# A change to a kernel

A Trainium2 kernel in raw Bass. Each change is traced through the code before it is run; then its result is given, and at the end why.

## The inputs

The reference program's inputs, by name, type and shape:

~~~text
x: float32 [32, 56, 128]
ctx_1024: float32 [32, 1500, 128]
L0_attn_W_Q: float32 [16, 64, 128]
L0_attn_b_Q: float32 [16, 64]
L0_attn_W_K: float32 [16, 64, 128]
L0_attn_b_K: float32 [16, 64]
L0_attn_W_V: float32 [16, 64, 128]
L0_attn_b_V: float32 [16, 64]
L0_attn_W_O: float32 [16, 128, 64]
L0_attn_b_O: float32 [128]
L0_ffn_cn_w1: float32 [128, 128]
L0_ffn_cn_b1: float32 [128]
L0_ffn_cn_w2: float32 [128, 64]
L0_ffn_cn_b2: float32 [64]
L0_ffn_cn_w3: float32 [64, 32]
L0_ffn_cn_b3: float32 [32]
L0_ffn_cn_w4: float32 [32, 1]
L0_ffn_cn_b4: float32 [1]
L0_ffn_gc_w1: float32 [128, 64]
L0_ffn_gc_b1: float32 [64]
L0_ffn_gc_w2: float32 [64, 32]
L0_ffn_gc_b2: float32 [32]
L0_ffn_gc_w3: float32 [32, 1]
L0_ffn_gc_b3: float32 [1]
L0_ffn_adaptive_range: float32 [1]
L1_attn_conv_weight: float32 [128, 1, 4]
L1_attn_conv_bias: float32 [128]
L1_attn_Wr_w: float32 [128, 128]
L1_attn_Wr_b: float32 [128]
L1_attn_Wi_w: float32 [128, 128]
L1_attn_Wi_b: float32 [128]
L1_attn_log_a: float32 [128]
L1_attn_out_w: float32 [128, 128]
L1_attn_norm_w: float32 [128]
L1_xattn_Wq: float32 [128, 128]
L1_xattn_bq: float32 [128]
L1_xattn_Wk: float32 [128, 128]
L1_xattn_bk: float32 [128]
L1_xattn_Wv: float32 [128, 128]
L1_xattn_bv: float32 [128]
L1_xattn_Wo: float32 [128, 128]
L1_xattn_bo: float32 [128]
L1_ffn_classifier_weight: float32 [40, 128]
L1_ffn_e_score_correction_bias: float32 [40]
L1_ffn_gate_up_proj: float32 [40, 128, 128]
L1_ffn_down_proj: float32 [32, 128, 64]
L2_attn_Wq: float32 [128, 512]
L2_attn_Wk: float32 [128, 512]
L2_attn_Wv: float32 [128, 512]
L2_attn_Wo: float32 [512, 128]
L2_xattn_Wq: float32 [16, 128, 8]
L2_xattn_bq: float32 [16, 8]
L2_xattn_Wk: float32 [16, 128, 8]
L2_xattn_bk: float32 [16, 8]
L2_xattn_Wv: float32 [16, 128, 8]
L2_xattn_bv: float32 [16, 8]
L2_xattn_Wo: float32 [128, 128]
L2_xattn_bo: float32 [128]
L2_ffn_W1: float32 [8, 512, 128]
L2_ffn_W2: float32 [8, 128, 512]
L2_ffn_Wr: float32 [8, 128]
L3_attn_norm1_w: float32 [128]
L3_attn_norm2_w: float32 [128]
L3_attn_g_wq: float32 [128, 128]
L3_attn_g_kv_down: float32 [128, 32]
L3_attn_g_k_up: float32 [32, 32]
L3_attn_g_v_up: float32 [32, 32]
L3_attn_g_wo: float32 [128, 128]
L3_attn_l_wq: float32 [128, 128]
L3_attn_l_wk: float32 [128, 32]
L3_attn_l_wv: float32 [128, 32]
L3_attn_l_wo: float32 [128, 128]
L3_xattn_Wq: float32 [128, 128]
L3_xattn_bq: float32 [128]
L3_xattn_Wk: float32 [128, 128]
L3_xattn_bk: float32 [128]
L3_xattn_Wv: float32 [128, 128]
L3_xattn_bv: float32 [128]
L3_xattn_Wo: float32 [128, 128]
L3_xattn_bo: float32 [128]
L3_ffn_r1_w: float32 [64, 134]
L3_ffn_r1_b: float32 [64]
L3_ffn_r2_w: float32 [32, 64]
L3_ffn_w_up: float32 [32, 512, 128]
L3_ffn_w_down: float32 [32, 128, 256]
L3_ffn_a_up: float32 [16, 256, 128]
L3_ffn_a_down: float32 [16, 128, 128]
~~~

## The kernel

This version passes the check below. Parts that the changes do not touch are left out, as marked.

~~~python
from contextlib import ExitStack
import numpy as np
import concourse.bass as bass
from concourse import mybir
ALU = mybir.AluOpType
ACT = mybir.ActivationFunctionType
F32 = mybir.dt.float32
AX_X = mybir.AxisListType.X
P = 128
B = 32
S = 56
SP = 64
NP_ = B // 2
# ... lines 14 to 19 left out
CB = B // CH
CT = CB * S
CW = CB * SP
HX = 16
# ... lines 24 to 27 left out
    def __init__(self, engine, semaphore, done=0):
        self.engine, self.semaphore, self.done, self.n = engine, semaphore, done, 0
# ... lines 30 to 33 left out
class Chip:
    def __init__(self, nc, ctx, dram):
# ... lines 36 to 39 left out
        self.ps = ctx.enter_context(nc.psum_tensor("ps", [P, 8, 512], F32))
# ... lines 41 to 48 left out
        self.norm_sems = {k: ctx.enter_context(nc.semaphore("norm_" + k)) for k in ("centred", "squared", "power", "log", "inverse", "out")}
# ... lines 50 to 67 left out
def load_stage(chip, out):
    nc = chip.nc
    x_landed = chip.sem("x_landed")
    cleared = chip.sem("cleared")
    ident_cleared = chip.sem("ident_cleared")
    with nc.Block() as block:
        @block.sync
        def _(sp):
            sp.wait_ge(cleared, 1)
# ... lines 77 to 80 left out
        def _(dve):
            nc.vector.memset(chip.x[:], 0.0).then_inc(cleared, 1)
# ... lines 83 to 108 left out
class Norm:
    def __init__(self, chip, src, dst, centre, squares, roots, banks, weight=None):
        self.chip, self.nc, self.ps, self.s = chip, chip.nc, chip.ps, chip.norm_sems
# ... lines 112 to 123 left out
    def power(self, pe, c):
        pe.wait_ge(self.s["squared"], self.done + c + 1)
# ... lines 126 to 128 left out
    def square(self, act, c):
        if self.with_mean:
            act.wait_ge(self.s["centred"], self.done_centred + c + 1)
        self.nc.scalar.activation(self.by_batch(self.squares[c]), self.centred[c], ACT.Square).then_inc(self.s["squared"], 1)
# ... lines 133 to 148 left out
def normalise(chip, src, dst, centre, weight=None):
    nc = chip.nc
    tag = str(chip.norm_calls)
    with ExitStack() as own, nc.Block(no_gpsimd_drain=True) as block:
        sq = own.enter_context(nc.sbuf_tensor("norm_sq" + tag, [P, CH, CT], F32))
        root = own.enter_context(nc.sbuf_tensor("norm_root" + tag, [P, CH, CT], F32))
# ... lines 155 to 193 left out
def self_attention_0(chip):
    nc, ps, xn, x = chip.nc, chip.ps, chip.xn, chip.x
    DH = 64
    HJ = HX // 2
    GB, GC = 4, 4 * S
    GROUPS, TILES = B // GB, 8
    SCORES, VALUES, TURN = 2, 4, 6
# ... lines 201 to 207 left out
    with ExitStack() as own:
# ... lines 209 to 230 left out
        def wait(engine, semaphore, value):
            if value > 0:
                engine.wait_ge(semaphore, value)
# ... lines 234 to 243 left out
        def _(pe):
# ... lines 245 to 258 left out
            def make_values(n):
                if n == 0:
                    pe.wait_ge(bias_ready, 1)
                wait(pe, v_kept, n)
                for b in range(2):
                    for odd in range(2):
                        mm = nc.tensor.matmul(ps[64 * odd:64 * odd + 64, VALUES + b, :], xn[:, 2 * n + b, :], wv[:, 512 * odd:512 * odd + 512],
                                              start=True, stop=True)
                mm.then_inc(v_done, 1)
# ... lines 268 to 310 left out
            for n in range(-1, NP_):
# ... lines 312 to 321 left out
                if n + 1 < NP_:
                    make_values(n + 1)
            project_out(GROUPS - 1)
        @block.scalar
        def _(act):
# ... lines 327 to 341 left out
            def keep_values(n):
                act.wait_ge(v_done, n + 1)
                wait(act, mixed, n - 1)
                nc.scalar.copy(v[n % 2][:], ps[:, VALUES:VALUES + 2, :]).then_inc(v_kept, 1)
# ... lines 346 to 349 left out
            for n in range(-1, NP_):
# ... lines 351 to 355 left out
                if n + 1 < NP_:
                    exponentials(n + 1)
                    keep_values(n + 1)
# ... lines 359 to 420 left out
    nc, ps, xn, x = chip.nc, chip.ps, chip.xn, chip.x
# ... lines 422 to 434 left out
        def wait(engine, semaphore, value):
            if not isinstance(value, int) or value > 0:
                engine.wait_ge(semaphore, value)
# ... lines 438 to 556 left out
def coupled_twist(chip):
    nc, ps, xn, x = chip.nc, chip.ps, chip.xn, chip.x
    CYCLES = 3
    cleared, landed, ready = chip.sem("ct_cleared"), chip.sem("ct_landed"), chip.sem("ct_constants_ready")
# ... lines 561 to 565 left out
    with ExitStack() as own:
# ... lines 567 to 590 left out
        def _(sp):
            sp.wait_ge(cleared, 4)
# ... lines 593 to 640 left out
        def _(dve):
            for buffer in (weights, biases, cw4, gw3):
                nc.vector.memset(buffer[:], 0.0).then_inc(cleared, 1)
# ... lines 644 to 666 left out
def gated_recurrence(chip):
    nc, ps, xn, x = chip.nc, chip.ps, chip.xn, chip.x
# ... lines 669 to 674 left out
    h_ready, out_done, squared, power_done, root_kept, added = (
        chip.sem("gr_" + k) for k in ("h_ready", "out_done", "squared", "power_done", "root_kept", "added"))
    with ExitStack() as own:
# ... lines 678 to 693 left out
        def _(pe):
# ... lines 695 to 704 left out
            for c in range(CH):
                pe.wait_ge(squared, c + 1)
                nc.tensor.matmul(ps[:, 4 + c, :], chip.mean[:], work[:, CW * c:CW * c + CW], start=True, stop=True).then_inc(power_done, 1)
        @block.scalar
        def _(act):
# ... lines 710 to 726 left out
            for c in range(CH):
# ... lines 728 to 730 left out
                nc.scalar.activation(work[:, CW * c:CW * c + CW], out_sb[:, c, :], ACT.Square).then_inc(squared, 1)
# ... lines 732 to 797 left out
def cross_attention(chip, layer, scale):
    nc, ps, xn, x = chip.nc, chip.ps, chip.xn, chip.x
# ... lines 800 to 810 left out
    turned_done, exp_done, mixed, mixed_kept, folded, mix_kept = (
        chip.sem(tag + k) for k in ("turned_done", "exp_done", "mixed", "mixed_kept", "folded", "mix_kept"))
# ... lines 813 to 821 left out
    def wait(engine, semaphore, value):
        if value > 0:
            engine.wait_ge(semaphore, value)
    with ExitStack() as own:
# ... lines 826 to 838 left out
        nothing = sbuf("nothing", [P, KB])
# ... lines 840 to 923 left out
        def _(pe):
# ... lines 925 to 938 left out
            def make_values(i, r):
                if r == 0:
                    pe.wait_ge(rest_landed, 5 * 16)
                    if i == 0:
                        pe.wait_ge(lead_rest, 2)
                    wait(pe, k_kept, NB_ * (min(i + 2, B) - LEAD_KEYS))
                    wait(pe, mix_kept, i - 2)
                    wait(pe, added, (i - 2) // CB)
                else:
                    pe.wait_ge(v_kept, VR * i + r)
                for c in range(VC):
                    k = VC * r + c
                    mm = nc.tensor.matmul(ps[0:ROWS[k], TURNS, P * c:P * c + P], ctx_t[i % CONTEXTS][:, CHUNK[k]], wv[:], start=True, stop=True)
                mm.then_inc(v_done, 1)
# ... lines 953 to 963 left out
            def turn_tops(i, h):
                pe.wait_ge(tops_split, 2 * i + h + 1)
                wait(pe, mixed_kept, 2 * i + h - 1)
# ... lines 967 to 979 left out
            def mix_values(i, h):
                pe.wait_ge(exp_done, PR * i + HP_ * h + HP_)
                wait(pe, mixed_kept, 2 * i + h)
# ... lines 983 to 991 left out
            def fold(i):
                pe.wait_ge(mixed_kept, 2 * i + 2)
# ... lines 994 to 1023 left out
            def one_pass(i):
                for step in range(PR):
# ... lines 1026 to 1033 left out
                    if step in VALUE_STEPS and has(i + 1):
                        make_values(i + 1, VALUE_STEPS.index(step))
# ... lines 1036 to 1050 left out
        def _(act):
# ... lines 1052 to 1071 left out
            def keep_values(i, r):
                act.wait_ge(v_done, VR * i + r + 1)
                if i == 1 and r == 0:
                    act.wait_ge(values_filled, 2)
                nc.scalar.copy(values[i % 2][:, VC * r:VC * r + VC, 0:PR * (PF + 1)].rearrange("p c (j f) -> p c j f", f=PF + 1)[:, :, :, 0:PF],
                               ps[:, TURNS, :].rearrange("p (c j f) -> p c j f", c=VC, f=PF)).then_inc(v_kept, 1)
# ... lines 1078 to 1084 left out
            def keep_mixed(i, half):
                act.wait_ge(mixed, 2 * i + half + 1)
                nc.scalar.copy(quarters[i % 2][:, half].rearrange("p c s -> p (c s)"), ps[:, MIX, RW * half:RW * half + RW]).then_inc(mixed_kept, 1)
# ... lines 1088 to 1114 left out
            def one_pass(i):
                for step in range(PR):
# ... lines 1117 to 1130 left out
                    if step in VALUE_STEPS and has(i + 1):
                        keep_values(i + 1, VALUE_STEPS.index(step))
# ... lines 1133 to 1348 left out
    nc, ps, xn, x = chip.nc, chip.ps, chip.xn, chip.x
# ... lines 1350 to 1431 left out
    nc, ps, xn, x = chip.nc, chip.ps, chip.xn, chip.x
# ... lines 1433 to 1488 left out
    nc, ps, xn = chip.nc, chip.ps, chip.xn
# ... lines 1490 to 1523 left out
    nc, ps, xn, x = chip.nc, chip.ps, chip.xn, chip.x
# ... lines 1525 to 1657 left out
def mixture_3(chip):
    nc, ps, xn = chip.nc, chip.ps, chip.xn
# ... lines 1660 to 1666 left out
    sems = ("cleared landed tokens_turned tokens_kept stats_ready stats_turned stats_kept hidden_done hidden_kept squared rooted"
            " weights_turned weights_kept scores_ready scores_turned scores_kept chain rows_ready slots_ready slots_turned slots_kept stored")
    s = {k: chip.sem("m3_" + k) for k in sems.split()}
    with ExitStack() as kept, ExitStack() as own:
# ... lines 1671 to 1690 left out
        def _(sp):
            sp.wait_ge(s["cleared"], 4)
# ... lines 1693 to 1729 left out
        def _(act):
# ... lines 1731 to 1733 left out
            act.wait_ge(s["squared"], 1)
# ... lines 1735 to 1748 left out
        def _(dve):
            step = Step(dve, s["chain"])
            for buffer in (r1, r1s, r2, rb):
                nc.vector.memset(buffer[:], 0.0).then_inc(s["cleared"], 1)
# ... lines 1753 to 1765 left out
            nc.vector.tensor_reduce(stats[:, :, 1], by_token[:], AX_X, ALU.add).then_inc(s["squared"], 1)
# ... lines 1767 to 1798 left out
def linear_attention_2(chip):
    nc, ps, xn, x = chip.nc, chip.ps, chip.xn, chip.x
    DH, HG, HJ = 32, 4, HX // 4
    GB, GC = 4, 4 * S
    GROUPS = B // GB
    MIXING, VALUES, OUT, MADE = 4, 4, 5, 6
    sems = ("queries_landed values_landed out_landed masks_landed cleared made made_kept products_done lhs_done rhs_done mixing_done"
            " mixing_kept v_done v_kept mixed mixed_kept projected added")
    s = {k: chip.sem("la_" + k) for k in sems.split()}
    with ExitStack() as own:
        def sbuf(name, shape):
            return own.enter_context(nc.sbuf_tensor("la_" + name, shape, F32))
        wq, wk, wv = (sbuf(n, [P, HX * DH]) for n in ("wq", "wk", "wv"))
        wo = sbuf("wo", [P, HJ, P])
        left, right, decay = sbuf("left", [P, SP]), sbuf("right", [P, SP]), sbuf("decay", [P, SP])
        q, k = ([sbuf("%s%d" % (n, u), [P, HJ, GC]) for u in range(2)] for n in "qk")
        v = [sbuf("v%d" % u, [P, HX * DH]) for u in range(2)]
        lhs, rhs = ([sbuf("%s%d" % (n, u), [P, HG, 2 * HJ, S]) for u in range(2)] for n in ("lhs", "rhs"))
        mixing = sbuf("mixing", [P, 2, HX // 2, S])
        mixed = sbuf("mixed", [P, HJ, B, S])
        squares = [t[:, 2 * c:2 * c + 2].rearrange("p g a s -> p (g a s)")[:, 0:CT] for t in lhs for c in range(2)]
        roots = [t[:, 2 * c:2 * c + 2].rearrange("p g a s -> p (g a s)")[:, 0:CT] for t in rhs for c in range(2)]
        norm = Norm(chip, x, xn, True, squares, roots, (4, 5, 6, 7))
        products = ps[:, 0:HG, 0:CT].rearrange("p g (a s) -> p g a s", s=S)
        def wait(engine, name, value):
            if value > 0:
                engine.wait_ge(s[name], value)
        def projection(n):
            g = (n + 3) // 2 if n % 2 == 1 else (n + 2) // 2
            return (g, n % 2 == 1) if g < GROUPS else None
        def number(g, queries):
            return 2 * g + (not queries)
        block = own.enter_context(nc.Block(no_gpsimd_drain=True))
        @block.sync
        def _(sp):
            for dst, name, landed in ((wq, "L2_attn_Wq", "queries_landed"), (wk, "L2_attn_Wk", "queries_landed"), (wv, "L2_attn_Wv", "values_landed"),
                                      (left, "la_left", "masks_landed"), (right, "la_right", "masks_landed"), (decay, "la_decay", "masks_landed"),
                                      (wo, "L2_attn_Wo", "out_landed")):
                sp.dma_start(dst[:], chip.dram[name]).then_inc(s[landed], 16)
        @block.tensor
        def _(pe):
            def project(g, queries):
                wait(pe, "made_kept", number(g, queries))
                wait(pe, "mixed_kept", 2 * (g - 2) + 1 + (not queries))
                whole = wq if queries else wk
                for j in range(HJ):
                    mm = nc.tensor.matmul(ps[:, MADE + j // 2, GC * (j % 2):GC * (j % 2) + GC], whole[:, P * j:P * j + P], xn[:, GB * g:GB * g + GB, 0:S],
                                          start=True, stop=True)
                mm.then_inc(s["made"], 1)
            def make_products(n):
                g = n // 2
                pe.wait_ge(s["made_kept"], 2 * g + 2)
                if n == 0:
                    pe.wait_ge(s["cleared"], 1)
                wait(pe, "lhs_done", n)
                wait(pe, "rhs_done", n)
                for j in range(HJ):
                    for b in range(2):
                        cols = slice(S * (2 * (n % 2) + b), S * (2 * (n % 2) + b) + S)
                        for head in range(HG):
                            r = slice(DH * head, DH * head + DH)
                            for twice in range(2):
                                mm = nc.tensor.matmul(ps[64 * twice:64 * twice + S, head, S * (HJ * b + j):S * (HJ * b + j) + S], k[g % 2][r, j, cols],
                                                      q[g % 2][r, j, cols], start=True, stop=True)
                mm.then_inc(s["products_done"], 1)
            def mix_masked(n):
                pe.wait_ge(s["rhs_done"], n + 1)
                pe.wait_ge(s["lhs_done"], n + 1)
                pe.wait_ge(s["v_kept"], n + 1)
                wait(pe, "added", (n - 1) // 4)
                for h in range(HX):
                    for b in range(2):
                        at = HJ * b + h // HG
                        mm = nc.tensor.matmul(ps[64 * b:64 * b + S, MIXING + h // 8, S * (h % 8):S * (h % 8) + S], lhs[n % 2][:, h % HG, at, :],
                                              rhs[n % 2][:, h % HG, at, :], start=True, stop=True)
                mm.then_inc(s["mixing_done"], 1)
            def make_values(n):
                wait(pe, "mixing_kept", n)
                for b in range(2):
                    mm = nc.tensor.matmul(ps[64 * b:64 * b + 64, VALUES, :], xn[:, 2 * n + b, :], wv[:], start=True, stop=True)
# ... lines 1879 to 1884 stand in the diff
                    for head in range(HG):
                        for b in range(2):
                            h, r = HG * j + head, slice(64 * b, 64 * b + S)
                            mm = nc.tensor.matmul(ps[DH * head:DH * head + DH, MADE + b, S * j:S * j + S], v[n % 2][r, DH * h:DH * h + DH],
                                                  mixing[r, h // 8, h % 8, :], start=True, stop=True)
                mm.then_inc(s["mixed"], 1)
            def project_out(c):
                pe.wait_ge(s["mixed_kept"], 4 * c + 4)
                wait(pe, "mixing_kept", min(4 * c + 5, NP_))
                for j in range(HJ):
                    mm = nc.tensor.matmul(ps[:, OUT, 0:CT], wo[:, j, :], mixed[:, j, CB * c:CB * c + CB, :], start=(j == 0), stop=(j == HJ - 1))
                mm.then_inc(s["projected"], 1)
            for c in range(CH):
                norm.centre(pe, c)
            for c in range(CH):
                norm.power(pe, c)
            pe.wait_ge(s["queries_landed"], 2 * 16)
            norm.wait_scaled(pe, 0)
            norm.wait_scaled(pe, 3)
            project(0, True)
            project(0, False)
            pe.wait_ge(s["values_landed"], 16)
            for n in range(-1, NP_):
                if n + 1 < NP_:
                    make_products(n + 1)
                if n >= 0:
                    mix_masked(n)
# ... lines 1912 to 1921 stand in the diff
                    project_out(n // 4 - 1)
            project_out(CH - 1)
        @block.scalar
        def _(act):
            def keep_made(g, queries):
                wait(act, "products_done", 2 * (g - 1))
                act.wait_ge(s["made"], number(g, queries) + 1)
                nc.scalar.copy((q if queries else k)[g % 2].rearrange("p (a h) c -> p a (h c)", h=2), ps[:, MADE:MADE + 2, 0:2 * GC]).then_inc(s["made_kept"], 1)
            def keep_values(n):
                act.wait_ge(s["v_done"], n + 1)
                wait(act, "mixed", n - 1)
                nc.scalar.copy(v[n % 2][:], ps[:, VALUES, :]).then_inc(s["v_kept"], 1)
            def keep_mixed(n):
                act.wait_ge(s["mixed"], n + 1)
                nc.scalar.copy(mixed[:, :, 2 * n:2 * n + 2, :].rearrange("p j b s -> p b j s"),
                               ps[:, MADE:MADE + 2, 0:GC].rearrange("p b (j s) -> p b j s", s=S)).then_inc(s["mixed_kept"], 1)
            nc.scalar.preload_act_table_set("natural_log")
            for c in range(CH):
                norm.square(act, c)
            for c in range(CH):
                norm.log(act, c)
            for c in range(CH):
                norm.inverse(act, c)
            keep_made(0, True)
            keep_made(0, False)
            for n in range(-1, NP_):
# ... lines 1948 to 1957 stand in the diff
                pool.sem_clear(semaphore)
        @block.vector
        def _(dve):
            def mask(n, goal, table, done):
                dve.wait_ge(s["products_done"], n + 1)
                wait(dve, "mixing_done", n - 1)
                nc.vector.tensor_tensor(goal[n % 2][:], products, spread(spread(table[:, 0:S], 1, 2 * HJ), 1, HG), ALU.mult).then_inc(s[done], 1)
            def keep_mixing(n):
                dve.wait_ge(s["mixing_done"], n + 1)
                wait(dve, "mixed", n)
                nc.vector.tensor_tensor(mixing[:], ps[:, MIXING:MIXING + 2, 0:CT].rearrange("p k (h s) -> p k h s", s=S),
                                        spread(spread(decay[:, 0:S], 1, HX // 2), 1, 2), ALU.mult).then_inc(s["mixing_kept"], 1)
            def add(c):
                goal = x[:, CB * c:CB * c + CB, 0:S]
                dve.wait_ge(s["projected"], c + 1)
                nc.vector.tensor_tensor(goal, goal, norm.by_batch(ps[:, OUT, 0:CT]), ALU.add).then_inc(s["added"], 1)
            for c in range(CH):
# ... lines 1975 to 1982 stand in the diff
                    mask(n + 1, lhs, left, "lhs_done")
                if n >= 0:
                    keep_mixing(n)
                if n + 1 < NP_:
                    mask(n + 1, rhs, right, "rhs_done")
                if n > 0 and n % 4 == 0:
                    add(n // 4 - 1)
            add(CH - 1)
    chip.release()
ROTARY_TABLES = dict(cos=(0, S), sin=(S, 2 * S), seen=(2 * S, 3 * S), mean8=(3 * S, 3 * S + P), pair=(3 * S + P, 3 * S + P + HX // 2),
                     parity=(3 * S + P + 8, 3 * S + P + 10), ones=(3 * S + P + 10, 3 * S + P + 74), norm=(3 * S + P + 74, 3 * S + P + 75))
W_Q, W_Q_SWAPPED, W_K, W_K_SWAPPED, W_V, W_O, W_DOWN = 0, 1, 2, 3, 4, 6, 7
def rotary_attention(chip, tag, latent, last):
    nc, ps, xn, x = chip.nc, chip.ps, chip.xn, chip.x
    LAT, HJ, QUAD = 32, HX // 2, 4
    UNITS = 2 * CH
    SCALE = DX ** -0.5
    sems = ("landed pads_clear latent_done latent_kept made squared power log root turned roped normed diag_ready v_done v_kept scores_done"
            " masked exp_done mixed ratio scaled projected added")
    s = {k: chip.sem(tag + k) for k in sems.split()}
    with ExitStack() as own:
        def sbuf(name, shape):
            return own.enter_context(nc.sbuf_tensor(tag + name, shape, F32))
        w, tables = sbuf("w", [P, 8, P]), sbuf("tables", [P, 3 * S + P + 75])
        table = {k: tables[:, a:b] for k, (a, b) in ROTARY_TABLES.items()}
        ones = table["ones"].rearrange("p (e c) -> p e c", e=2)
        normed, low = sbuf("normed", [P, B, SP]), sbuf("low", [LAT, B, SP])
        norm_squares = [sbuf("norm_square%d" % c, [P, CT]) for c in range(CH)]
        norm_roots = [sbuf("norm_root%d" % c, [P, CT]) for c in range(CH)]
        roped, root = ([sbuf("%s%d" % (k, n), [P, CT]) for n in range(UNITS)] for k in ("roped", "root"))
        sines = [sbuf("sines%d" % n, [P, CT]) for n in range(2)]
        qn, k_parity = sbuf("qn", [P, B, S]), sbuf("k_parity", [P, B, 2, SP])
        diag = [sbuf("diag%d" % u, [P, HJ, S]) for u in range(3)]
        probs = [sbuf("probs%d" % u, [P, HJ, S]) for u in range(QUAD)]
        values = [sbuf("values%d" % u, [P, HJ, 32]) for u in range(QUAD)]
        inverse, mix = sbuf("inverse", [P, QUAD * S]), sbuf("mix", [P, B, S])
        norm = Norm(chip, xn, normed, False, [v[:] for v in norm_squares], [v[:] for v in norm_roots], (4, 5, 6, 7), table["norm"])
        rows = slice(0, LAT) if latent else slice(0, P)
        source = low if latent else normed
        chunk = [slice(CB * c, CB * c + CB) for c in range(CH)]
        block = own.enter_context(nc.Block(no_gpsimd_drain=True))
        def unit(n):
            return n // 2, n % 2 == 0
        def wait(engine, name, value):
            if value > 0:
                engine.wait_ge(s[name], value)
        @block.sync
        def _(sp):
            sp.dma_start(tables[:], chip.dram["L3_attn_%stables" % tag]).then_inc(s["landed"], 16)
            sp.dma_start(w[:], chip.dram["L3_attn_%sweights" % tag]).then_inc(s["landed"], 16)
        @block.tensor
        def _(pe):
            def compress(c):
                norm.wait_scaled(pe, c)
                nc.tensor.matmul(ps[0:LAT, 4 + c, 0:CT], w[:, W_DOWN, 0:LAT], normed[:, chunk[c], 0:S], start=True, stop=True).then_inc(s["latent_done"], 1)
            def make(n):
                c, queries = unit(n)
                norm.wait_scaled(pe, c)
                if latent and not queries:
                    pe.wait_ge(s["latent_kept"], c + 1)
                wait(pe, "roped", n - 1)
                wait(pe, "squared", n - 1)
                for k in range(2):
                    if queries:
                        weight, tokens = w[:, W_Q + k, :], normed[:, chunk[c], 0:S]
                    else:
                        weight, tokens = w[rows, W_K + k, :], source[rows, chunk[c], 0:S]
                    nc.tensor.matmul(ps[:, 2 * (n % 2) + k, 0:CT], weight, tokens, start=True, stop=True).then_inc(s["made"], 1)
            def power(n):
                pe.wait_ge(s["squared"], n + 1)
                if latent and n < 4:
                    pe.wait_ge(s["latent_kept"], n + 1)
                wait(pe, "log", n - 3)
                nc.tensor.matmul(ps[:, 4 + n % 4, 0:CT], table["mean8"], root[n][:], start=True, stop=True).then_inc(s["power"], 1)
            def make_values(b):
                wait(pe, "v_kept", b - 1)
                if b == 1:
                    pe.wait_ge(s["log"], UNITS)
                if b == 0:
                    pe.wait_ge(s["roped"], UNITS)
                    pe.wait_ge(s["pads_clear"], 1)
                for odd in range(2):
                    mm = nc.tensor.matmul(ps[64 * odd:64 * odd + 64, 3 + 4 * (b % 2), 0:P], source[rows, b, :], w[rows, W_V + odd, :],
                                          start=True, stop=True)
                mm.then_inc(s["v_done"], 1)
# ... lines 2068 to 2075 stand in the diff
            def mix_values(b):
                bank, first = 4 + b // QUAD % 2, S * (b % QUAD)
                pe.wait_ge(s["exp_done"], b + 1)
                pe.wait_ge(s["v_kept"], b + 1)
                if b == 0:
                    pe.wait_ge(s["log"], UNITS)
                if b % QUAD == 0:
                    wait(pe, "scaled", b // QUAD - 1)
                for stationary, column in ((None, first), (ones, QUAD * S + first)):
                    for e in range(2):
                        for i in range(HJ // 2):
                            weight = values[b % QUAD][:, 2 * i + e, :] if stationary is None else stationary[:, e, :]
                            mm = nc.tensor.matmul(ps[32 * i:32 * i + 32, bank, column:column + S], weight, probs[b % QUAD][:, 2 * i + e, :],
                                                  start=(e == 0), stop=(e == 1))
                mm.then_inc(s["mixed"], 1)
            def project(c):
                pe.wait_ge(s["scaled"], CB // QUAD * (c + 1))
                wait(pe, "added", c)
                nc.tensor.matmul(ps[:, 6, 0:CT], w[:, W_O, :], mix[:, chunk[c], :], start=True, stop=True).then_inc(s["projected"], 1)
            for c in range(CH):
                norm.power(pe, c)
            pe.wait_ge(s["landed"], 2 * 16)
            if latent:
                for c in range(CH):
                    compress(c)
            make(0)
            make(1)
            for n in range(2, UNITS):
                make(n)
                power(n - 2)
            power(UNITS - 2)
            power(UNITS - 1)
            for t in range(B + 2):
                if t < B:
                    make_values(t)
                    scores(t)
                if t > 1:
                    mix_values(t - 2)
                if t % CB == 3 and t > CB:
                    project((t - CB) // CB)
            project(CH - 1)
        @block.scalar
        def _(act):
            def keep_latent(c):
                act.wait_ge(s["latent_done"], c + 1)
                nc.scalar.copy(low[:, chunk[c], 0:S], norm.by_batch(ps[0:LAT, 4 + c, 0:CT])).then_inc(s["latent_kept"], 1)
            def square(n):
                act.wait_ge(s["made"], 2 * n + 1)
                nc.scalar.activation(root[n][:], ps[:, 2 * (n % 2), 0:CT], ACT.Square).then_inc(s["squared"], 1)
            def log(n):
                act.wait_ge(s["power"], n + 1)
                nc.scalar.activation(root[n][:], ps[:, 4 + n % 4, 0:CT], ACT.Ln, bias=chip.eps[:, 1:2]).then_inc(s["log"], 1)
            def inverse_root(n):
                act.wait_ge(s["log"], n + 1)
                nc.scalar.activation(root[n][:], root[n][:], ACT.Exp, scale=-0.5).then_inc(s["root"], 1)
            def keep_values(b):
                act.wait_ge(s["v_done"], b + 1)
                if b == 0:
                    act.wait_ge(s["pads_clear"], 1)
                wait(act, "mixed", b - 3)
                goal = values[b % QUAD].rearrange("p (i e) c -> p i (e c)", e=2)
                for e in range(2):
                    last_copy = nc.scalar.copy(goal[:, :, 48 * e:48 * e + 16],
                                               ps[:, 3 + 4 * (b % 2), 0:P].rearrange("p (i c) -> p i c", c=32)[:, :, 16 * e:16 * e + 16])
                last_copy.then_inc(s["v_kept"], 1)
            def exponentials(b):
                act.wait_ge(s["masked"], b + 1)
                nc.scalar.activation(probs[b % QUAD][:], probs[b % QUAD][:], ACT.Exp).then_inc(s["exp_done"], 1)
            nc.scalar.preload_act_table_set("natural_log")
            for c in range(CH):
                norm.square(act, c)
            for c in range(CH):
                norm.log(act, c)
            for c in range(CH):
                norm.inverse(act, c)
            nc.scalar.preload_act_table_set("natural_log")
            if latent:
                for c in range(CH):
                    keep_latent(c)
            for n in range(UNITS):
                square(n)
                if n > 1:
                    log(n - 2)
            log(UNITS - 2)
            log(UNITS - 1)
            for n in range(UNITS):
                inverse_root(n)
            for b in range(B):
                keep_values(b)
                exponentials(b)
        @block.gpsimd
        def _(pool):
            def spread_queries(b):
                pool.wait_ge(s["normed"], 3 * (b // CB) + 1)
                wait(pool, "scores_done", b - 2)
                nc.gpsimd.tensor_tensor(diag[b % 3][:], spread(qn[:, b, :], 1, HJ), spread(table["pair"], 2, S), ALU.mult).then_inc(s["diag_ready"], 1)
            nc.gpsimd.memset(normed[:, :, S:], 0.0)
            nc.gpsimd.memset(low[:, :, S:], 0.0)
            for u in range(QUAD):
                nc.gpsimd.memset(values[u][:], 0.0)
            nc.gpsimd.memset(k_parity[:, :, :, S:], 0.0).then_inc(s["pads_clear"], 1)
            pool.wait_ge(s["landed"], 2 * 16)
            for b in range(B):
                spread_queries(b)
        @block.vector
        def _(dve):
            def rope(n):
                dve.wait_ge(s["made"], 2 * n + 2)
                wait(dve, "roped", n - 1)
                nc.vector.tensor_tensor(norm.by_batch(sines[n % 2][:]), norm.by_batch(ps[:, 2 * (n % 2) + 1, 0:CT]), spread(table["sin"], 1, CB), ALU.mult).then_inc(s["turned"], 1)
                dve.wait_ge(s["squared"], n + 1)
                nc.vector.tensor_tensor(norm.by_batch(roped[n][:]), norm.by_batch(ps[:, 2 * (n % 2), 0:CT]), spread(table["cos"], 1, CB), ALU.mult).then_inc(s["turned"], 1)
                dve.wait_ge(s["turned"], 2 * n + 2)
                nc.vector.tensor_tensor(roped[n][:], roped[n][:], sines[n % 2][:], ALU.add).then_inc(s["roped"], 1)
# ... lines 2190 to 2196 stand in the diff
                    for odd in range(2):
                        nc.vector.scalar_tensor_tensor(k_parity[:, chunk[c], odd, 0:S], norm.by_batch(roped[n][:]), table["parity"][:, odd:odd + 1],
                                                       norm.by_batch(root[n][:]), ALU.mult, ALU.mult).then_inc(s["normed"], 1)
            def add_mask(b):
                dve.wait_ge(s["scores_done"], b + 1)
                wait(dve, "mixed", b - 3)
                nc.vector.scalar_tensor_tensor(probs[b % QUAD][:], ps[:, b % 3, 0:CT].rearrange("p (j s) -> p j s", s=S), SCALE, spread(table["seen"], 1, HJ),
                                               ALU.mult, ALU.add).then_inc(s["masked"], 1)
            def scale_mix(g):
                bank = 4 + g % 2
                dve.wait_ge(s["mixed"], QUAD * g + QUAD)
                nc.vector.reciprocal(inverse[:], ps[:, bank, QUAD * S:2 * QUAD * S]).then_inc(s["ratio"], 1)
                dve.wait_ge(s["ratio"], g + 1)
                nc.vector.tensor_tensor(mix[:, QUAD * g:QUAD * g + QUAD, :].rearrange("p b s -> p (b s)"), ps[:, bank, 0:QUAD * S], inverse[:],
                                        ALU.mult).then_inc(s["scaled"], 1)
            def add_residual(c):
                goal = xn[:, chunk[c], 0:S]
                dve.wait_ge(s["projected"], c + 1)
                nc.vector.tensor_tensor(goal, goal, norm.by_batch(ps[:, 6, 0:CT]), ALU.add).then_inc(s["added"], 1)
                if last:
                    dve.wait_ge(s["added"], c + 1)
                    nc.vector.tensor_tensor(x[:, chunk[c], 0:S], x[:, chunk[c], 0:S], goal, ALU.add)
            dve.wait_ge(s["landed"], 2 * 16)
            for c in range(CH):
# ... lines 2221 to 2231 stand in the diff
                    add_residual((t - CB) // CB)
            add_residual(CH - 1)
def rotary_attention_3(chip):
    rotary_attention(chip, "g_", True, False)
    rotary_attention(chip, "l_", False, True)
CROSS = [lambda chip: cross_attention(chip, 1, DX ** -0.5), lambda chip: cross_attention(chip, 2, P ** -0.5), lambda chip: cross_attention(chip, 3, DX ** -0.5)]
STAGES = [coupled_twist, gated_recurrence, CROSS[0], mixture_1, linear_attention_2, CROSS[1], mixture_2, rotary_attention_3, CROSS[2], mixture_3]
NORMALISING = CROSS + [linear_attention_2]
def more_layouts(a, d):
    ctx = a["ctx_1024"]
    d["ctx_t"] = ctx.transpose(0, 2, 1)
    d["L0_attn_W_O"] = a["L0_attn_W_O"].reshape(4, 2, 2, P, 64).transpose(1, 4, 2, 0, 3).reshape(P, 8, P)
    d["L0_attn_b_V"] = a["L0_attn_b_V"].reshape(4, 2, 2, 64).transpose(1, 3, 2, 0).reshape(P, 8)
    padded = np.concatenate([ctx, np.zeros((B, NC_ * KT - NK, P), np.float32)], axis=1)
    d["ctx_n"] = padded.reshape(B, NC_, KT, P).transpose(0, 2, 1, 3)
    for k in ("w1", "w2", "w3", "w4"):
        d["L0_ffn_cn_" + k] = a["L0_ffn_cn_" + k]
    for k in ("w1", "w2", "w3"):
        d["L0_ffn_gc_" + k] = a["L0_ffn_gc_" + k]
    for k in ("cn_b1", "cn_b2", "cn_b3", "cn_b4", "gc_b1", "gc_b2", "gc_b3", "adaptive_range"):
        d["L0_ffn_" + k] = a["L0_ffn_" + k].reshape(-1, 1)
    twist = np.zeros((P, P), np.float32)
    for m in range(P):
        twist[(m + 64) % P, m] = (1.0, -1.0, -1.0, 1.0)[m // 32]
    d["twist"] = twist
    for k in ("Wr_w", "Wi_w", "out_w"):
        d["L1_attn_" + k] = a["L1_attn_" + k].T
    d["L1_attn_conv_weight"] = a["L1_attn_conv_weight"][:, 0, :]
    for k in ("conv_bias", "Wr_b", "Wi_b", "log_a", "norm_w"):
        d["L1_attn_" + k] = a["L1_attn_" + k].reshape(-1, 1)
    for n in (1, 2, 3):
        for k in ("Wq", "Wk", "Wv", "Wo"):
            w = a["L%d_xattn_%s" % (n, k)]
            d["L%d_xattn_%s" % (n, k)] = w if n == 1 or (n == 2 and k == "Wo") else w.transpose(1, 0, 2).reshape(P, P) if n == 2 else w.T
        for k in ("Wq", "Wk"):
            w = d["L%d_xattn_%s" % (n, k)]
            d["L%d_xattn_%s" % (n, k)] = w.reshape(P, 2, 4, 2, DX).transpose(0, 1, 3, 4, 2).reshape(P, P)
        for k in ("bq", "bk"):
            a["L%d_xattn_%s" % (n, k)] = a["L%d_xattn_%s" % (n, k)].reshape(2, 4, 2, DX).transpose(0, 2, 3, 1)
        for k in ("bq", "bk", "bv", "bo"):
            d["L%d_xattn_%s" % (n, k)] = a["L%d_xattn_%s" % (n, k)].reshape(-1, 1)
    head_of_feature = np.arange(P) // DX
    d["own_head"] = (head_of_feature[:, None] == np.arange(HX)).astype(np.float32)
    row = np.arange(P)[:, None]
    d["parity"] = (row // 32 % 2 == np.arange(2)).astype(np.float32)
    d["place"] = np.zeros((P, 2, 2, 64), np.float32)
    for parity in range(2):
        for f in range(DX * parity, DX * parity + DX):
            for g in range(HP_):
                d["place"][32 * g + f, parity, 0, PF * g + f] = 1.0
                d["place"][32 * g + PF, parity, 1, PF * g + f] = 1.0
    line = np.arange(P - TALL)[:, None, None]
    marked = (line % HP_ == np.arange(PR)[:, None] % HP_) & (line < PARTS * HP_) & (np.arange(WIDE // 2) < NK // 2)
    two_of_minus_one = np.where(marked, np.uint32(0xBF80BF80), np.uint32(0)).astype(np.uint32).view(np.float32)
    d["pair_rows"] = two_of_minus_one.reshape(P - TALL, PR * WIDE // 2)
    def blocks(*parts):
        return np.stack(parts, axis=3)
    w = a["L1_ffn_gate_up_proj"][:32].reshape(16, 2, 2, 64, P)
    gate, up = (w[:, :, k].reshape(16, 1, P, P).transpose(0, 3, 1, 2) for k in range(2))
    down = a["L1_ffn_down_proj"].reshape(16, 2, P, 64).transpose(0, 1, 3, 2).reshape(16, P, 1, P)
    d["L1_ffn_experts"] = blocks(gate, up, down)
    d["L1_ffn_classifier_weight"] = a["L1_ffn_classifier_weight"].T
    d["L1_ffn_e_score_correction_bias"] = a["L1_ffn_e_score_correction_bias"].reshape(1, -1)
    d["L2_ffn_Wr"] = a["L2_ffn_Wr"].T
    d["L2_ffn_experts"] = blocks(a["L2_ffn_W1"].reshape(8, 4, P, P).transpose(0, 3, 1, 2),
                                 a["L2_ffn_W2"].reshape(8, P, 4, P).transpose(0, 3, 2, 1))
    for n, groups, subs in (("", 32, 2), ("a", 16, 1)):
        w = a["L3_ffn_a_up" if n else "L3_ffn_w_up"].reshape(groups, 2, subs, P, P)
        gate, up = (w[:, k].transpose(0, 3, 1, 2) for k in range(2))
        down = a["L3_ffn_a_down" if n else "L3_ffn_w_down"].reshape(groups, P, subs, P).transpose(0, 3, 2, 1)
        d["L3_ffn_adapters" if n else "L3_ffn_experts"] = blocks(gate, up, down)
    d["L3_ffn_r1"] = a["L3_ffn_r1_w"][:, :P].T
    d["L3_ffn_r1_stats"] = a["L3_ffn_r1_w"][:, P:].T
    d["L3_ffn_r2"] = a["L3_ffn_r2_w"].T
    d["L3_ffn_r1_b"] = a["L3_ffn_r1_b"].reshape(-1, 1)
    cap = int(1.25 * B * S / 32)
    d["slot"] = np.arange(1, P + 1, dtype=np.float32).reshape(P, 1)
    d["slot_names"] = np.broadcast_to(np.arange(1, cap + 1, dtype=np.float32), (P, cap))
    for k in ("Wq", "Wk", "Wv"):
        d["L2_attn_" + k] = a["L2_attn_" + k]
# ... lines 2312 to 2395 left out
~~~

## The check

Each version is built for the chip and then run in the instruction-level simulator with its race detector on. The run must end, and the outputs must be finite and agree with the reference within bounds. A version can fail by a data race, a semaphore race, a deadlock, NaN or inf, wrong values, a read of memory that it has not written, or a refusal by the build. The simulator fills memory that was never written with NaN and refuses most reads of bytes that still belong to an earlier tile.

## Change 1, to the kernel above

~~~diff
--- before.py
+++ after.py
@@ -1879,6 +1879,7 @@
                 mm.then_inc(s["v_done"], 1)
             def mix_values(n):
                 pe.wait_ge(s["mixing_kept"], n + 1)
+                wait(pe, "mixed_kept", n)
                 last = projection(n)
                 pe.wait_ge(s["made_kept"], number(*last) + 1 if last else 2 * GROUPS)
                 for j in range(HJ):
@@ -1912,10 +1913,10 @@
                 part = projection(n)
                 if part:
                     project(*part)
+                if n + 1 < NP_:
+                    make_values(n + 1)
                 if n >= 0:
                     mix_values(n)
-                if n + 1 < NP_:
-                    make_values(n + 1)
                 if n > 0 and n % 4 == 0:
                     if n == 4:
                         pe.wait_ge(s["out_landed"], 16)
@@ -1948,10 +1949,10 @@
                 part = projection(n)
                 if part:
                     keep_made(*part)
+                if n + 1 < NP_:
+                    keep_values(n + 1)
                 if n >= 0:
                     keep_mixed(n)
-                if n + 1 < NP_:
-                    keep_values(n + 1)
         @block.gpsimd
         def _(pool):
             for semaphore in chip.used_sems:
@@ -1975,8 +1976,8 @@
                 norm.scale(dve, c)
             for c in range(CH):
                 norm.wait_scaled(dve, c)
-            nc.vector.memset(ps[:, 0:HG, :], 0.0)
-            nc.vector.memset(ps[:, MIXING:MIXING + 2, :], 0.0).then_inc(s["cleared"], 1)
+            nc.vector.memset(ps[:, MIXING:MIXING + 2, :], 0.0)
+            nc.vector.memset(ps[:, 0:HG, :], 0.0).then_inc(s["cleared"], 1)
             dve.wait_ge(s["masks_landed"], 3 * 16)
             for n in range(-1, NP_):
                 if n + 1 < NP_:
@@ -2068,8 +2069,6 @@
             def scores(b):
                 pe.wait_ge(s["normed"], 3 * (b // CB) + 3)
                 pe.wait_ge(s["diag_ready"], b + 1)
-                if b == 0:
-                    pe.wait_ge(s["squared"], UNITS)
                 wait(pe, "masked", b - 2)
                 nc.tensor.matmul(ps[:, b % 3, 0:CT], k_parity[:, b].rearrange("p k s -> p (k s)"), diag[b % 3].rearrange("p j s -> p (j s)"),
                                  start=True, stop=True).then_inc(s["scores_done"], 1)
@@ -2190,7 +2189,8 @@
             def normalise_unit(n):
                 c, queries = unit(n)
                 dve.wait_ge(s["root"], n + 1)
-                wait(dve, "roped", n + 1)
+                if n < 2:
+                    dve.wait_ge(s["roped"], UNITS)
                 if queries:
                     nc.vector.tensor_tensor(qn[:, chunk[c], :], norm.by_batch(roped[n][:]), norm.by_batch(root[n][:]), ALU.mult).then_inc(s["normed"], 1)
                 else:
@@ -2221,11 +2221,13 @@
                 norm.scale(dve, c)
             for n in range(UNITS):
                 rope(n)
-            for n in range(UNITS):
-                normalise_unit(n)
+            normalise_unit(0)
+            normalise_unit(1)
             for t in range(B + 2):
                 if t < B:
                     add_mask(t)
+                if t % CB in (1, 3) and t < B - CB:
+                    normalise_unit(2 * (t // CB + 1) + t % CB // 2)
                 if t % QUAD == 1 and t > QUAD:
                     scale_mix((t - QUAD) // QUAD)
                 if t % CB == 4 and CB < t < B:
~~~

### Trace

**Step 1. The hunks.**
1. `mix_values(n)` (PE) gains `wait(pe, "mixed_kept", n)`; it writes banks 6 and 7.
2. PE loop: `make_values(n + 1)` (bank 4, `v_done`) now precedes `mix_values(n)`.
3. ACT loop: `keep_values(n + 1)` (`v`, `v_kept`) now precedes `keep_mixed(n)` (`mixed`, `mixed_kept`).
4. The DVE memsets swap: banks 4-5 first without an increment, banks 0-3 second with `cleared`.
5. `scores(0)` loses its wait for `squared` at UNITS.
6. `normalise_unit` waits for `roped` at UNITS, only for n < 2.
7. Units 2 to 7 move into the DVE t loop, at `t % CB in (1, 3)` and `t < B - CB`.

**Step 2. Sizes.** CH's line is left out. `n // 4 - 1` over pairs, banks `4 + c` and `number... 2 * GROUPS` fit CB = 8, CH = 4, CT = 448, UNITS = 8, NP_ = 16, GROUPS = 8.

**Step 3. What the old ACT order supplied.** Formerly `v_kept` at n+1 also meant `keep_mixed(n-1)` was finished, so `mix_masked(n)` shielded banks 6-7. That implication is gone. Which writers of banks 6-7 needed it?
- `project` waits `mixed_kept` at `2 * (g - 2) + 1 + (not queries)`. At n=1, g=2 with queries gives 1; at n=2, g=2 with keys gives 2; at n=11, g=7 gives 11; at n=12, keys, 12. It always equals n, so `keep_mixed(n-1)` is finished.
- `mix_values(n)` has a projection before it up to n=12. At n=13, `projection(13)` gives g=8, hence None, and `made_kept` at 16 says nothing about `keep_mixed(12)`. The added `wait(pe, "mixed_kept", n)` with 13 covers it, and 14 and 15 likewise.
- `project_out(c)` reads `mixed` and waits `mixed_kept` at 4c+4 itself.

The lost implication is replaced for every bank writer.

**Step 4. Can the new order overwrite `v` or bank 4?** `keep_values(n+1)` writes `v[(n+1) % 2]`, last read by `mix_values(n-1)`. Its wait is `wait(act, "mixed", n)`, which counts mixes 0 to n-1. At n=0 there is no wait and v[1] is fresh; at n=1, `mixed` ≥ 1 frees v[0]; at n=14, `mixed` ≥ 14 frees v[1] after mix 13. Meanwhile `mix_values(n)` reads the other slot.

`make_values(n+1)` writes bank 4 after `mixing_kept` ≥ n+1, so `keep_mixing(n)` has read it. The earlier reader `keep_values(n)` finished before `mix_masked(n)` by `v_kept` ≥ n+1. `mix_masked(n+1)` rewrites bank 4 only after `v_kept` ≥ n+2. Bank 5 is separate: `project_out` waits `mixing_kept` at n+1, and the next `mix_masked` waits `added` at n//4.

**Step 5. Is there a cycle?**
- n=-1: PE issues `make_products(0)`, `project(1, True)`, `make_values(0)`. ACT does `keep_made`, then `keep_values(0)`; `keep_mixed` is skipped.
- n=0: PE does products(1), needing `lhs_done` and `rhs_done` at 1 from DVE's trip -1. `mix_masked(0)` needs `v_kept` 1, `project(1, False)` needs only `made_kept` 3. `make_values(1)` needs `mixing_kept` 1, which DVE gives after `mask(1, lhs)` with products(1) done. `mix_values(0)` needs `made_kept` 4. ACT: `keep_made`, `keep_values(1)` on `v_done` 2, `keep_mixed(0)` on `mixed` 1.
- n=7: `keep_mixing(7)` needs `mixed` 7, from PE's previous trip. `mix_values(7)` needs `mixed_kept` 7, from ACT's previous trip, whose `keep_values(7)` used `v_done` 8 from PE's trip 6.
- n=15: no products or values; `mix_values(15)` needs `mixed_kept` 15, then `project_out(3)` needs 16 and `mixing_kept` min(17, 16).

Each wait points at an earlier trip or at an instruction earlier in the same trip, so no cycle forms.

**Step 6. The memsets.** Is bank 4 clear before PE writes it? `make_products(0)` waits `cleared` at 1, now on the later memset of banks 0-3. PE's `make_values(0)` follows. The Trainium skill's ScalarE/VectorE queue statement says strict FIFO, and its DRAIN section holds the next VectorE operation until the pipe empties; the bank 4-5 memset is the earlier one and the increment belongs to a larger one after it. The skill warns that DRAIN is no visibility fence, but that measured case is a same-engine read at once behind a write's tail; here a whole 4-bank memset intervenes. Both memsets come behind `norm.wait_scaled(dve, c)` for all chunks, so the norm's use of banks 4-7 is over as before. `keep_mixing` still finds rows 56-63 of bank 5 written.

**Step 7. The removed wait on `squared`.** `scores(0)` writes bank 0, read last by `square(6)` on ACT and `rope(6)` on DVE. PE's preceding `make_values(0)` waits `pe.wait_ge(s["roped"], UNITS)`. Each `rope(n)` contains `dve.wait_ge(s["squared"], n + 1)` before the increment, so `roped` 8 carries `squared` 8. Banks 1 and 2 follow from the same wait. The removed line was redundant.

**Step 8. `normalise_unit` timing.** Units 0 and 1 wait `roped` 8; all eight `rope` calls stand before them on DVE. Later units follow on the same engine, so every `roped[n]` is finished. `root` at n+1 is still waited each time.

Loop by hand: t=1 gives unit 2, t=3 unit 3, t=9 unit 4, t=11 unit 5, t=17 unit 6, t=19 unit 7; t=25 is excluded by t < 24. Order 2..7 is kept, hence `normed` counts 3, 4, 6, 7, 9, 10, 12.

Does anyone starve? `scores(0)` to `scores(7)` need 3, present before the loop. `spread_queries(8)` needs 4 and `scores(8)` needs 6, given by t=3, while DVE first waits for `scores_done` 9 at t=8. `scores(16)` needs 9, given at t=11; `scores(24)` needs 12, given at t=19. `scale_mix(1)` at t=9 needs `mixed` 8, thus `scores(9)`, with `normed` 6 long present. ACT's eight `inverse_root` calls all precede its b loop, so `root` cannot depend on `masked`.

**Step 9. New overlap in SBUF.** Unit 3 at t=3 writes `k_parity[:, chunk[1], odd, 0:S]` while PE reads `k_parity[:, b]` for b below 8: different batches. Unit 2 writes `qn[:, chunk[1], :]` while GpSimd reads chunk 0. Neither `root[n]` nor `roped[n]` is reused by the b loop; `probs`, `inverse` and `mix` are separate tensors. The pads at S: are disjoint bytes, and PE waited `pads_clear`. Operands and shapes are unchanged, so legality is too.

**Step 10. Forecast.** No fault was found. The riskiest new access is `mix_values(13)` writing banks 6-7, with no projection before it and `keep_mixed(12)` no longer implied; `wait(pe, "mixed_kept", n)` closes it. Next comes `scores(0)` on bank 0, closed by `roped` at UNITS. The version should pass.

Verdict before the run: it passes the check (chance of passing: 93 in 100).

### Result

The version passed the check. It also gave the right result on a Trainium2 chip.

## Why change 1 passed

A near version failed with a data race:

~~~text
PsumBankConflict: PSUM bank conflict (core 0): PE WRITE(ps) and the earlier Activation READ(ps) both use PSUM bank 6, partitions 0-31, and nothing orders them: the earlier instruction is Activation instruction #1037 and engine PE is only synchronized with Activation instructions through #1036.
Prior Instruction I-22485 : ACT TensorCopy wait:S[la_mixed]>=13 out=[dt.float32@la_mixed_set+1344:[[7168, 128], [56, 2], [1792, 4], [1, 56]]] in=[dt.float32@ps_set+3072:[[4096, 128], [512, 2], [1, 224]]]  update:S[la_mixed_kept]++1
[cut]
~~~

From that version to this one:

~~~diff
--- before.py
+++ after.py
@@ -1880,4 +1880,5 @@
             def mix_values(n):
                 pe.wait_ge(s["mixing_kept"], n + 1)
+                wait(pe, "mixed_kept", n)
                 last = projection(n)
                 pe.wait_ge(s["made_kept"], number(*last) + 1 if last else 2 * GROUPS)
~~~

`keep_values(n + 1)` now stands before `keep_mixed(n)` on ACT. So `pe.wait_ge(s["v_kept"], n + 1)` in `mix_masked(n)` no longer implies that `keep_mixed(n - 1)` has read banks 6 and 7. Up to n = 12, `project` closes this: its `mixed_kept` value, `2 * (g - 2) + 1 + (not queries)`, equals n (11 at n = 11, 12 at n = 12). At n = 13, `projection(13)` gives g = 8 and returns None. Only `wait(pe, "mixed_kept", n)` then holds back `mix_values(13)`.

The near version lacks that line. Its message names the ACT read that waits for `S[la_mixed]>=13`, with output offset 1344 = 2 · 12 · 56 and input offset 3072 = 6 · 512. This is `keep_mixed(12)` reading from bank 6, instruction #1037. PE is synchronised through #1036, which fits `keep_values(13)`, the wait inside `mix_masked(13)`. The PE write is not named; it is likely `mix_values(13)`, the first write of these banks without a projection before it. In the kernel before the change, `keep_mixed(12)` preceded `keep_values(13)`, so `v_kept` covered it.

The rule is the skill's: two engines may not use one PSUM bank and quadrant at once, so a semaphore must order them.

The trace in hindsight. Step 3 decided it: it found n = 13 as the first trip without a projection and closed it with the added wait; the near run's message shows the same read. Recounted: `normed` 3, 4, 6, 7, 9, 10, 12 and units 2 to 7 at t = 1, 3, 9, 11, 17, 19 are right. Step 2 inferred the values of CB and CH from other printed lines, because CH's line is left out, and step 6 took the norm's finish on faith, because the body of `wait_scaled` is left out. Step 6 also leans on the DRAIN for the swapped memsets, though the skill adds that an operation not held starts earlier. The pass raises no objection there; the chip's right result by itself proves no order. The removed `squared` wait does not rest on the run: `roped` at UNITS covers it by code.

To carry over. When two copies swap places on one engine, list each bank whose reuse relied on the later copy's semaphore implying the earlier one. Check the last trips, where another instruction's wait, here the projection's, drops out.
